# A change to a kernel

A Trainium2 kernel in raw Bass. Each change is traced through the code before it is run; then its result is given, and at the end why.

## The inputs

From the reference program:

~~~python
kernel_name = 'mk_dlrm_tower_d1_rec_r8_b0b5d6'
~~~

The reference program's inputs, by name, type and shape:

~~~text
dense_ctx: float32 [2048, 16]
ids: int32 [2048, 27]
tbl_0: float32 [1250, 128]
tbl_1: float32 [125000, 128]
tbl_2: float32 [12500, 128]
tbl_3: float32 [1000, 128]
tbl_4: float32 [1250, 128]
tbl_5: float32 [1000, 128]
tbl_6: float32 [1250, 128]
tbl_7: float32 [1250, 128]
tbl_8: float32 [1250, 128]
tbl_9: float32 [1250, 128]
tbl_10: float32 [12500, 128]
tbl_11: float32 [1250, 128]
tbl_12: float32 [1250, 128]
tbl_13: float32 [1250, 128]
tbl_14: float32 [12500, 128]
tbl_15: float32 [12500, 128]
tbl_16: float32 [12500, 128]
tbl_17: float32 [1000, 128]
tbl_18: float32 [12500, 128]
tbl_19: float32 [12500, 128]
tbl_20: float32 [1250, 128]
tbl_21: float32 [1000, 128]
tbl_22: float32 [12500, 128]
tbl_23: float32 [1250, 128]
tbl_24: float32 [1000, 128]
tbl_25: float32 [1250, 128]
tbl_26: float32 [1250, 128]
W_top1: float32 [367, 512]
b_top1: float32 [512]
W_top2: float32 [512, 256]
b_top2: float32 [256]
W_top3: float32 [256, 1]
~~~

## The kernel

This version passes the check below.

~~~python
from contextlib import ExitStack
import numpy as np
import concourse.bass as bass
from concourse import mybir
F32 = mybir.dt.float32
F32R = mybir.dt.float32r
I32 = mybir.dt.int32
U32 = mybir.dt.uint32
ALU = mybir.AluOpType
ACT = mybir.ActivationFunctionType
P = 128
BATCH = 2048
FEATURES = 27
DIM = 128
DENSE = 16
VOCAB = [1250, 125000, 12500, 1000, 1250, 1000, 1250, 1250, 1250, 1250, 12500, 1250, 1250, 1250,
         12500, 12500, 12500, 1000, 12500, 12500, 1250, 1000, 12500, 1250, 1000, 1250, 1250]
HIDDEN1, HIDDEN2 = 512, 256
N_HOT = [10] * 8
MOST_HOT, LEAST_HOT = max(N_HOT), min(N_HOT)
HOT = sorted(range(FEATURES), key=lambda f: (VOCAB[f], f))[:MOST_HOT]
COLD = [f for f in range(FEATURES) if f not in HOT] + HOT[LEAST_HOT:]
ORDER = COLD + HOT[:LEAST_HOT]
MOST_COLD = FEATURES - LEAST_HOT
CHUNKS_OF = [-(-VOCAB[f] // P) for f in HOT]
CHUNK_AT = [sum(CHUNKS_OF[:k]) for k in range(MOST_HOT)]
ALL_CHUNKS = sum(CHUNKS_OF)
MAX_CHUNKS = max(CHUNKS_OF)
WIDTHS = sorted(set(CHUNKS_OF))
TILES = BATCH // P
GROUP_TILES = 2
COLS = GROUP_TILES * P
GROUPS = TILES // GROUP_TILES
STRIPS = 4
STRIP = P // STRIPS
PAIR_COLS = FEATURES - 1
BANK_ROWS = 16
PAIR_BANKS = COLS // (STRIPS * BANK_ROWS)
TILE_BANKS = PAIR_BANKS // GROUP_TILES
FILL_RING = 4
IDS_RING = 6
ONE_HOT_RING = 20
RAW_SLOTS = 4
WARM = 10
def hot_fills(g):
    return [(k, min(2, N_HOT[g] - k)) for k in range(0, N_HOT[g], 2)]
def cold_fills(g):
    n = FEATURES - N_HOT[g]
    return [(c, min(4, n - c)) for c in range(0, n, 4)]
def order():
    steps = []
    for g in range(GROUPS):
        hot = [("hot", g, j) for j in range(len(hot_fills(g)))]
        cold = [[("cold", g, t, j) for j in range(len(cold_fills(g)))] for t in range(GROUP_TILES)]
        if g == 0:
            steps += hot[:3] + cold[0] + hot[3:] + [("pairs", g, 0)] + cold[1][:2] + [("pairs", g, 1)] + cold[1][2:]
        else:
            b = g - 1
            steps += [hot[0]] + ([("layer3", b - 1)] if b > 0 else [])
            steps += [("pairs", b, 2), hot[1], ("pairs", b, 3), hot[2]] + cold[0][:2] + [hot[3]] + cold[0][2:4]
            steps += hot[4:] + cold[0][4:] + [("layer1", b), ("pairs", g, 0)] + cold[1][:2]
            steps += [("layer2", b, 0), ("pairs", g, 1)] + cold[1][2:] + [("layer2", b, 1)]
    return steps + [("pairs", GROUPS - 1, 2), ("layer3", GROUPS - 2), ("pairs", GROUPS - 1, 3)]
STEPS = order()
def numbered(*kinds):
    return {step: n for n, step in enumerate(s for s in STEPS if s[0] in kinds)}
FILL = numbered("hot", "cold")
HOT_FILL = numbered("hot")
COLD_FILL = numbered("cold")
BANK = numbered("pairs")
NEXT_HOT = {a: b for a, b in zip(list(HOT_FILL), list(HOT_FILL)[1:])}
def halves(k):
    n = CHUNKS_OF[k]
    return (0, n // 2), (n // 2, n)
def one_hot_parts():
    found, chunk = {}, 0
    for step in HOT_FILL:
        k0, n = hot_fills(step[1])[step[2]]
        for k in range(k0, k0 + n):
            for half, (c0, c1) in enumerate(halves(k)):
                found[step, k, half] = len(found), chunk
                chunk += c1 - c0
    return found
PARTS = one_hot_parts()
PART_ENDS = [first + halves(k)[half][1] - halves(k)[half][0] for (_, k, half), (_, first) in PARTS.items()]
def runs_of(step):
    k0, n = hot_fills(step[1])[step[2]]
    widths = CHUNKS_OF[k0:k0 + n]
    return [(w, widths.index(w), widths.index(w) + widths.count(w)) for w in sorted(set(widths))]
def localised_through(n):
    return sum(len(runs_of(step)) for step in list(HOT_FILL)[:n + 1])
def parts_through(step):
    return max(number for (s, _, _), (number, _) in PARTS.items() if s == step) + 1
def parts_in_the_way(end):
    return sum(1 for last in ([0] + PART_ENDS)[:-1] if last < end - ONE_HOT_RING)
PAIRS = FEATURES * (FEATURES - 1) // 2
CHUNKS = -(-(PAIRS + DENSE) // P)
HIGH = FEATURES - STRIPS * CHUNKS
LOW_SLOTS = -(-(HIGH - 1) // STRIPS)
SLOTS = LOW_SLOTS + CHUNKS
K2 = HIDDEN1 // P
M2 = HIDDEN2 // P
MOVES = HIGH - 1
def place(i):
    strip = (i - 1) % STRIPS
    return strip, SLOTS - len(range(strip, PAIR_COLS, STRIPS)) + (i - 1) // STRIPS
def homes():
    filled = {i: i for i in range(HIGH, FEATURES)}
    found = {}
    def put(name, n, high):
        strip, slot = place(high)
        found[name] = strip, slot - LOW_SLOTS, filled[high]
        filled[high] += n
    put(0, DENSE, STRIP - DENSE)
    for low in reversed(range(1, HIGH)):
        put(low, low, min(filled, key=lambda i: (filled[i], i)))
    assert all(PAIR_COLS <= n <= STRIP for n in filled.values())
    return found
HOMES = homes()
ALL_LOWS = list(range(1, HIGH)) + [0]
def lows_of(chunk):
    return [low for low in ALL_LOWS if HOMES[low][1] == chunk]
LAST_ORDER = [2, 1, 0]
POOL_LAST_0, SP_LAST_0 = lows_of(0)[:2], lows_of(0)[2:]
def contraction_rows():
    def pair(i, j):
        hi, lo = max(ORDER[i], ORDER[j]), min(ORDER[i], ORDER[j])
        return hi * (hi - 1) // 2 + lo
    rows = [None] * (CHUNKS * P)
    for i in range(1, FEATURES):
        if i < HIGH:
            strip, chunk, first = HOMES[i]
        else:
            strip, chunk, first = place(i)[0], place(i)[1] - LOW_SLOTS, 0
        at = chunk * P + STRIP * strip + first
        rows[at:at + i] = [pair(i, j) for j in range(i)]
    strip, chunk, first = HOMES[0]
    at = chunk * P + STRIP * strip + first
    rows[at:at + DENSE] = range(PAIRS, PAIRS + DENSE)
    return rows
def wait_count(engine, semaphore, count):
    if count > 0:
        engine.wait_ge(semaphore, count)
def build(nc, ids, ids_hot, tables, dense, w1, w2, vectors_dram, out):
    with ExitStack() as ctx:
        def sb(name, shape, dtype=F32):
            return ctx.enter_context(nc.sbuf_tensor(name, shape, dtype))
        def sem(name):
            return ctx.enter_context(nc.semaphore(name))
        ids_sb = sb("ids_sb", [P, TILES * FEATURES], I32)
        rows = sb("rows", [P, GROUP_TILES, MOST_COLD, DIM])
        hot_ids = sb("hot_ids", [P, IDS_RING, 2 * COLS], I32)
        table_hi = sb("table_hi", [P, ALL_CHUNKS, DIM], F32R)
        table_lo = sb("table_lo", [P, ALL_CHUNKS, DIM], F32R)
        one_hot = sb("one_hot", [P, ONE_HOT_RING, COLS], F32R)
        first_row_int = sb("first_row_int", [P, len(WIDTHS)], I32)
        first_row = sb("first_row", [P, len(WIDTHS)])
        ident = sb("ident", [P, P])
        et = sb("et", [P, COLS, FEATURES])
        w1_sb = sb("w1_sb", [P, CHUNKS, HIDDEN1])
        w2_sb = sb("w2_sb", [P, K2, HIDDEN2])
        vectors = sb("vectors", [P, K2 + 2 * M2])
        b1_sb, b2_sb, w3_sb = vectors[:, 0:K2], vectors[:, K2:K2 + M2], vectors[:, K2 + M2:K2 + 2 * M2]
        y_row = sb("y_row", [1, COLS])
        work = sb("work", [P, max(SLOTS + K2 + M2, (RAW_SLOTS - 1) * MAX_CHUNKS * DIM // COLS), COLS])
        pair_cols = work[:, 0:SLOTS, :]
        low_cols, zt = work[:, 0:LOW_SLOTS, :], work[:, LOW_SLOTS:SLOTS, :]
        h1, h2 = work[:, SLOTS:SLOTS + K2, :], work[:, SLOTS + K2:SLOTS + K2 + M2, :]
        work_flat = work[:, :, :].rearrange("p a b -> p (a b)")
        raw = [work_flat[:, s * MAX_CHUNKS * DIM:(s + 1) * MAX_CHUNKS * DIM] for s in range(RAW_SLOTS - 1)]
        raw.append(w1_sb[:, :, :].rearrange("p a b -> p (a b)"))
        fill_ps = [ctx.enter_context(nc.psum_tensor(f"fill_ps{i}", [P, 512], F32)) for i in range(FILL_RING)]
        pair_ps = [ctx.enter_context(nc.psum_tensor(f"pair_ps{i}", [P, 512], F32)) for i in range(2)]
        mlp_ps = [ctx.enter_context(nc.psum_tensor(f"mlp_ps{i}", [P, 512], F32)) for i in range(2)]
        y_ps = mlp_ps[0][0:1, COLS:2 * COLS]
        first_ids_in = sem("first_ids_in")
        ids_in = sem("ids_in")
        rows_in = [[sem(f"rows_in{t}_{j}") for j in range(-(-MOST_COLD // 4))] for t in range(GROUP_TILES)]
        hot_ids_in = [sem(f"hot_ids_in{s}") for s in range(IDS_RING)]
        raw_in = [sem(f"raw_in{s}") for s in range(RAW_SLOTS)]
        hi_made = sem("hi_made")
        lo_made = sem("lo_made")
        hot_made = sem("hot_made")
        hot_used = sem("hot_used")
        consts = sem("consts")
        ident_ok = sem("ident_ok")
        first_row_ok = sem("first_row_ok")
        hot_ids_local = sem("hot_ids_local")
        cold_full = sem("cold_full")
        fill_moved = sem("fill_moved")
        pair_full = sem("pair_full")
        pair_moved_v = sem("pair_moved_v")
        pair_moved_a = sem("pair_moved_a")
        zt_clear = sem("zt_clear")
        z_in = sem("z_in")
        z_last_in = [sem(f"z_last_in{c}") for c in range(CHUNKS)]
        dense_in = sem("dense_in")
        w_in = sem("w_in")
        h1_full = sem("h1_full")
        h1_done = sem("h1_done")
        h2_full = sem("h2_full")
        h2_done = sem("h2_done")
        y_full = sem("y_full")
        y_done = sem("y_done")
        stored = sem("stored")
        N_W = 3
        LAST = GROUPS - 1
        block = ctx.enter_context(nc.Block())
        def complete_zt(engine, g, lows, landed):
            engine.wait_ge(pair_moved_v, (g + 1) * PAIR_BANKS)
            engine.wait_ge(pair_moved_a, (g + 1) * PAIR_BANKS)
            for low in lows:
                strip, chunk, first = HOMES[low]
                row = STRIP * strip + first
                if low == 0:
                    engine.dma_start(zt[row:row + DENSE, chunk, :],
                                     dense[:, g * COLS:(g + 1) * COLS]).then_inc(dense_in, 16)
                else:
                    from_row, slot = STRIP * place(low)[0], place(low)[1]
                    engine.dma_start(zt[row:row + low, chunk, :],
                                     low_cols[from_row:from_row + low, slot, :]).then_inc(landed, 16)
        def gathered(g, t, j):
            return 16 * sum(cold_fills(i)[j][1] for i in range(g + 1) if j < len(cold_fills(i)))
        def mlp_psum(m):
            return mlp_ps[m // 2][:, (m % 2) * COLS:(m % 2 + 1) * COLS]
        def raw_table(k):
            return raw[k % RAW_SLOTS][:, 0:CHUNKS_OF[k] * DIM].rearrange("p (c d) -> p c d", d=DIM)
        def load_hot_ids(engine, step):
            _, g, j = step
            k0, n = hot_fills(g)[j]
            slot = HOT_FILL[step] % IDS_RING
            engine.dma_start(hot_ids[:, slot, 0:n * COLS],
                             ids_hot[g, k0 * COLS:(k0 + n) * COLS].partition_broadcast(P)
                             ).then_inc(hot_ids_in[slot], 16)
        def move_pairs(engine, g, bank, strips, moved, copy):
            engine.wait_ge(pair_full, BANK["pairs", g, bank] + 1)
            for s in strips:
                frm = pair_ps[bank % 2][STRIP * s:STRIP * s + PAIR_COLS, 0:BANK_ROWS * PAIR_COLS].rearrange(
                    "p (r g) -> p g r", r=BANK_ROWS)
                at = bank // TILE_BANKS * P + s * STRIP + bank % TILE_BANKS * BANK_ROWS
                for q in range(STRIPS):
                    last = copy(pair_cols[STRIP * q:STRIP * q + PAIR_COLS, place(q + 1)[1]:, at:at + BANK_ROWS],
                                frm[:, q::STRIPS, :])
            last.then_inc(moved, 1)
        @block.sync
        def _(sp):
            def load_table(k):
                wait_count(sp, lo_made, k - RAW_SLOTS + 1)
                sp.dma_start(raw[k % RAW_SLOTS][:, 0:CHUNKS_OF[k] * DIM],
                             tables[HOT[k]].rearrange("(p c) d -> p (c d)", p=P)).then_inc(raw_in[k % RAW_SLOTS], 16)
            sp.dma_start(ids_sb[:, 0:FEATURES], ids[:, 0:FEATURES]).then_inc(first_ids_in, 16)
            for k in range(3):
                load_table(k)
            sp.dma_start(ids_sb[:, FEATURES:], ids[:, FEATURES:]).then_inc(ids_in, 16)
            for k in range(3, MOST_HOT):
                load_table(k)
            def store(g):
                sp.wait_ge(y_done, g + 1)
                sp.dma_start(out[0:1, g * COLS:(g + 1) * COLS], y_row[0:1, :]).then_inc(stored, 16)
            fills = list(HOT_FILL)
            for step in STEPS:
                if step[0] == "hot" and HOT_FILL[step] + IDS_RING < len(fills):
                    sp.wait_ge(hot_made, parts_through(step))
                    load_hot_ids(sp, fills[HOT_FILL[step] + IDS_RING])
                elif step[0] == "pairs" and step[2] == PAIR_BANKS - 1 and step[1] < LAST:
                    complete_zt(sp, step[1], ALL_LOWS, z_in)
                elif step[0] == "layer3":
                    store(step[1])
            complete_zt(sp, LAST, lows_of(2), z_last_in[2])
            complete_zt(sp, LAST, SP_LAST_0, z_in)
            store(LAST)
            sp.wait_ge(stored, 16 * GROUPS)
        @block.gpsimd
        def _(pool):
            for n, width in enumerate(WIDTHS):
                nc.gpsimd.iota(first_row_int[:, n:n + 1], pattern=[[0, 1]], base=0,
                               channel_multiplier=width).then_inc(consts, 1)
            nc.gpsimd.memset(ident[:, :], 0.0).then_inc(ident_ok, 1)
            pool.wait_ge(ident_ok, 1)
            nc.gpsimd.affine_select(out=ident[:, :], in_=ident[:, :], compare_op=ALU.not_equal, fill=1.0, base=0,
                                    pattern=[[-1, P]], channel_multiplier=1).then_inc(ident_ok, 1)
            pool.wait_ge(first_ids_in, 16)
            for g in range(GROUPS):
                for t in range(GROUP_TILES):
                    tile = g * GROUP_TILES + t
                    if tile == 1:
                        pool.wait_ge(ids_in, 16)
                    for j, (c0, n) in enumerate(cold_fills(g)):
                        if g > 0:
                            freed = ("cold", g - 1, t, min(j, len(cold_fills(g - 1)) - 1))
                            pool.wait_ge(cold_full, COLD_FILL[freed] + 1)
                        for c in range(c0, c0 + n):
                            f = COLD[c]
                            nc.gpsimd.indirect_dma_start(
                                out=rows[:, t, c, :], out_offset=None, in_=tables[f],
                                in_offset=bass.IndirectOffsetOnAxis(
                                    ap=ids_sb[:, tile * FEATURES + f:tile * FEATURES + f + 1].bitcast(U32), axis=0),
                            ).then_inc(rows_in[t][j], 16)
            complete_zt(pool, LAST, lows_of(1), z_last_in[1])
            complete_zt(pool, LAST, POOL_LAST_0, z_last_in[0])
        @block.tensor
        def _(pe):
            def fill_bank(step):
                n = FILL[step]
                wait_count(pe, fill_moved, n + 1 - FILL_RING)
                return fill_ps[n % FILL_RING]
            def transposes(step):
                _, g, t, j = step
                c0, n = cold_fills(g)[j]
                pe.wait_ge(rows_in[t][j], gathered(g, t, j))
                bank = fill_bank(step)
                for c in range(n):
                    last = nc.tensor.transpose(bank[:, c * P:(c + 1) * P], rows[:, t, c0 + c, :], ident[:, :])
                last.then_inc(cold_full, 1)
            def look_up(step):
                _, g, j = step
                k0, n = hot_fills(g)[j]
                bank = fill_bank(step)
                for k in range(k0, k0 + n):
                    if all(N_HOT[i] <= k for i in range(g)):
                        pe.wait_ge(hi_made, k + 1)
                        pe.wait_ge(lo_made, k + 1)
                    to = bank[:, (k - k0) * COLS:(k - k0 + 1) * COLS]
                    for half, (c0, c1) in enumerate(halves(k)):
                        part, first = PARTS[step, k, half]
                        pe.wait_ge(hot_made, part + 1)
                        for c in range(c0, c1):
                            hot = one_hot[:, (first + c - c0) % ONE_HOT_RING, :]
                            nc.tensor.matmul(to, table_hi[:, CHUNK_AT[k] + c, :], hot, start=(c == 0), stop=False)
                            last = nc.tensor.matmul(to, table_lo[:, CHUNK_AT[k] + c, :], hot,
                                                    start=False, stop=(c == CHUNKS_OF[k] - 1))
                        last.then_inc(hot_used, 1)
            def row_pairs(step):
                _, g, bank = step
                t = bank // TILE_BANKS
                if bank % TILE_BANKS == 0:
                    pe.wait_ge(fill_moved, 1 + max(FILL["cold", g, t, len(cold_fills(g)) - 1],
                                                   FILL["hot", g, len(hot_fills(g)) - 1]))
                wait_count(pe, pair_moved_v, BANK[step] - 1)
                wait_count(pe, pair_moved_a, BANK[step] - 1)
                for r in range(BANK_ROWS):
                    for s in range(STRIPS):
                        row = t * P + s * STRIP + bank % TILE_BANKS * BANK_ROWS + r
                        last = nc.tensor.matmul(
                            pair_ps[bank % 2][32 * s:32 * s + PAIR_COLS, r * PAIR_COLS:(r + 1) * PAIR_COLS],
                            et[:, row, 0:FEATURES - 1], et[:, row, 1:FEATURES], start=True, stop=True)
                last.then_inc(pair_full, 1)
            def layer1(g):
                if g == 0:
                    pe.wait_ge(w_in, 16 * N_W)
                pe.wait_ge(z_in, (g + 1) * (16 * MOVES))
                pe.wait_ge(dense_in, (g + 1) * 16)
                wait_count(pe, y_done, g)
                for m in range(K2):
                    for c in range(CHUNKS):
                        last = nc.tensor.matmul(mlp_psum(m), w1_sb[:, c, m * P:(m + 1) * P], zt[:, c, :],
                                                start=(c == 0), stop=(c == CHUNKS - 1))
                    if m % 2 == 1:
                        last.then_inc(h1_full, 1)
            def layer1_last():
                pe.wait_ge(fill_moved, len(FILL))
                for c in LAST_ORDER:
                    pe.wait_ge(z_last_in[c], 16 * len(lows_of(c) if c else POOL_LAST_0))
                    if c == 0:
                        pe.wait_ge(z_in, LAST * (16 * MOVES) + 16 * (len(SP_LAST_0) - 1))
                        pe.wait_ge(dense_in, 16 * GROUPS)
                    for m in range(K2):
                        last = nc.tensor.matmul(fill_ps[m][:, 0:COLS], w1_sb[:, c, m * P:(m + 1) * P], zt[:, c, :],
                                                start=(c == LAST_ORDER[0]), stop=(c == LAST_ORDER[-1]))
                        if c == LAST_ORDER[-1]:
                            last.then_inc(h1_full, 1)
            def layer2(g, m):
                for c in range(K2):
                    if m == 0:
                        done = c if g == LAST else max(c, 1)
                        pe.wait_ge(h1_done, g * K2 + done + 1)
                    last = nc.tensor.matmul(mlp_ps[m][:, 0:COLS], w2_sb[:, c, m * P:(m + 1) * P], h1[:, c, :],
                                            start=(c == 0), stop=(c == K2 - 1))
                last.then_inc(h2_full, 1)
            def layer3(g):
                for c in range(M2):
                    pe.wait_ge(h2_done, g * M2 + c + 1)
                    last = nc.tensor.matmul(y_ps, w3_sb[:, c:c + 1], h2[:, c, :],
                                            start=(c == 0), stop=(c == M2 - 1))
                last.then_inc(y_full, 1)
            pe.wait_ge(ident_ok, 2)
            for step in STEPS:
                if step[0] == "hot":
                    look_up(step)
                elif step[0] == "cold":
                    transposes(step)
                elif step[0] == "pairs":
                    row_pairs(step)
                elif step[0] == "layer1":
                    layer1(step[1])
                elif step[0] == "layer2":
                    layer2(step[1], step[2])
                else:
                    layer3(step[1])
            for _ in range(WARM):
                nc.tensor.matmul(mlp_ps[1][:, 0:COLS], w2_sb[:, 0, 0:P], h1[:, 0, :], start=True, stop=True)
            layer1_last()
            pe.wait_ge(y_done, LAST)
            for m in range(M2):
                layer2(LAST, m)
            layer3(LAST)
        @block.scalar
        def _(act):
            for step in list(HOT_FILL)[:IDS_RING]:
                load_hot_ids(act, step)
            def load_weights():
                act.wait_ge(lo_made, MOST_HOT)
                act.dma_start(w1_sb[:, :, :], w1.rearrange("(c p) n -> p c n", p=P)).then_inc(w_in, 16)
                act.dma_start(w2_sb[:, :, :], w2.rearrange("(c p) n -> p c n", p=P)).then_inc(w_in, 16)
                act.dma_start(vectors[:, :], vectors_dram).then_inc(w_in, 16)
            def make_high(k):
                act.wait_ge(raw_in[k % RAW_SLOTS], 16 * (k // RAW_SLOTS + 1))
                nc.scalar.copy(table_hi[:, CHUNK_AT[k]:CHUNK_AT[k] + CHUNKS_OF[k], :],
                               raw_table(k)).then_inc(hi_made, 1)
            def move_cold(step):
                _, g, t, j = step
                c0, n = cold_fills(g)[j]
                act.wait_ge(cold_full, COLD_FILL[step] + 1)
                nc.scalar.copy(et[:, t * P:(t + 1) * P, c0:c0 + n].rearrange("p r f -> p f r"),
                               fill_ps[FILL[step] % FILL_RING][:, 0:n * P].rearrange("p (f r) -> p f r", f=n)
                               ).then_inc(fill_moved, 1)
            def move_hot(step):
                _, g, j = step
                k0, n = hot_fills(g)[j]
                slot = ORDER.index(HOT[k0])
                if j == 0:
                    wait_count(act, pair_full, g * PAIR_BANKS)
                act.wait_ge(hot_used, parts_through(step))
                nc.scalar.copy(et[:, :, slot:slot + n].rearrange("p r f -> p f r"),
                               fill_ps[FILL[step] % FILL_RING][:, 0:n * COLS].rearrange("p (f r) -> p f r", f=n)
                               ).then_inc(fill_moved, 1)
            def relu1(g, m):
                last = g == LAST
                act.wait_ge(h1_full, g * (K2 // 2) + (m if last else m // 2) + 1)
                nc.scalar.activation(h1[:, m, :], fill_ps[m][:, 0:COLS] if last else mlp_psum(m), ACT.Relu,
                                     bias=b1_sb[:, m:m + 1]).then_inc(h1_done, 1)
            def relu2(g, m):
                act.wait_ge(h2_full, g * M2 + m + 1)
                nc.scalar.activation(h2[:, m, :], mlp_ps[m][:, 0:COLS], ACT.Relu,
                                     bias=b2_sb[:, m:m + 1]).then_inc(h2_done, 1)
            def pairs(step):
                _, g, bank = step
                if bank == 0:
                    if g == 0:
                        act.wait_ge(zt_clear, 1)
                    wait_count(act, z_in, g * (16 * MOVES))
                move_pairs(act, g, bank, (2, 3), pair_moved_a, nc.scalar.copy)
            early = []
            for k in range(4):
                make_high(k)
            for step in STEPS:
                if step[0] == "hot":
                    if step[1] == 0:
                        for k in range(2 * step[2] + 4, min(2 * step[2] + 6, MOST_HOT)):
                            make_high(k)
                    if step[1] > 0 and step[2] < 2:
                        early.append(step)
                        continue
                    move_hot(step)
                    if step == ("hot", 0, len(hot_fills(0)) - 1):
                        load_weights()
                elif step[0] == "cold":
                    move_cold(step)
                elif step[0] == "pairs":
                    pairs(step)
                    if step[2] == PAIR_BANKS - 1:
                        for filled in early:
                            move_hot(filled)
                        early = []
                elif step[0] == "layer1":
                    if step[1] == 0:
                        act.wait_ge(w_in, 16 * N_W)
                    for m in range(K2):
                        relu1(step[1], m)
                elif step[0] == "layer2":
                    relu2(step[1], step[2])
            for m in range(K2):
                relu1(LAST, m)
            for m in range(M2):
                relu2(LAST, m)
        @block.vector
        def _(dve):
            dve.wait_ge(consts, len(WIDTHS))
            nc.vector.tensor_copy(first_row[:, :], first_row_int[:, :]).then_inc(first_row_ok, 1)
            dve.wait_ge(first_row_ok, 1)
            def make_low(k):
                c0, c1 = CHUNK_AT[k], CHUNK_AT[k] + CHUNKS_OF[k]
                dve.wait_ge(raw_in[k % RAW_SLOTS], 16 * (k // RAW_SLOTS + 1))
                dve.wait_ge(hi_made, k + 1)
                nc.vector.tensor_tensor(table_lo[:, c0:c1, :], raw_table(k), table_hi[:, c0:c1, :].bitcast(F32),
                                        ALU.subtract).then_inc(lo_made, 1)
            def localise_ids(step):
                slot = HOT_FILL[step] % IDS_RING
                dve.wait_ge(hot_ids_in[slot], 16 * (HOT_FILL[step] // IDS_RING + 1))
                for width, k0, k1 in runs_of(step):
                    ids = hot_ids[:, slot, k0 * COLS:k1 * COLS]
                    n = WIDTHS.index(width)
                    nc.vector.tensor_scalar(ids.bitcast(F32), ids, first_row[:, n:n + 1], None, ALU.subtract
                                            ).then_inc(hot_ids_local, 1)
            def make_one_hots(step, k):
                slot = HOT_FILL[step] % IDS_RING
                k0 = hot_fills(step[1])[step[2]][0]
                ids = hot_ids[:, slot, (k - k0) * COLS:(k - k0 + 1) * COLS].bitcast(F32)
                dve.wait_ge(hot_ids_local, localised_through(HOT_FILL[step]))
                for half, (c0, c1) in enumerate(halves(k)):
                    part, first = PARTS[step, k, half]
                    wait_count(dve, hot_used, parts_in_the_way(first + c1 - c0))
                    for c in range(c0, c1):
                        last = nc.vector.tensor_scalar(one_hot[:, (first + c - c0) % ONE_HOT_RING, :], ids,
                                                       float(c), None, ALU.is_equal)
                    last.then_inc(hot_made, 1)
            def output(g):
                dve.wait_ge(y_full, g + 1)
                wait_count(dve, stored, 16 * g)
                nc.vector.tensor_copy(y_row[0:1, :], y_ps).then_inc(y_done, 1)
            def tables_of(step):
                k0, n = hot_fills(step[1])[step[2]]
                return range(k0, k0 + n)
            localise_ids(("hot", 0, 0))
            for step in HOT_FILL:
                if step[1] == 0:
                    for k in tables_of(step):
                        make_low(k)
                        make_one_hots(step, k)
                        if k == tables_of(step)[0]:
                            localise_ids(NEXT_HOT[step])
            dve.wait_ge(lo_made, MOST_HOT)
            nc.vector.memset(zt, 0.0).then_inc(zt_clear, 1)
            dve.wait_ge(zt_clear, 1)
            for step in STEPS:
                if step[0] == "hot" and NEXT_HOT.get(step, ("hot", 0, 0))[1] > 0:
                    following = NEXT_HOT[step]
                    for k in tables_of(following):
                        make_one_hots(following, k)
                        if k == tables_of(following)[0] and following in NEXT_HOT:
                            localise_ids(NEXT_HOT[following])
                elif step[0] == "pairs":
                    _, g, bank = step
                    if bank == 0:
                        wait_count(dve, z_in, g * (16 * MOVES))
                    move_pairs(dve, g, bank, (0, 1), pair_moved_v, nc.vector.tensor_copy)
                elif step[0] == "layer3":
                    output(step[1])
            output(LAST)
def kernel(**inputs):
    import concourse.bacc as bacc
    from concourse.bass_utils import run_bass_kernel_spmd
    nc = bacc.Bacc("TRN2", target_bir_lowering=False, num_devices=1)
    arrays = {}
    def dram(name, array):
        array = np.ascontiguousarray(array)
        arrays[name] = array
        return nc.dram_tensor(name, array.shape, mybir.dt.from_np(array.dtype), kind="ExternalInput").ap()
    def by_tile(columns):
        n = columns.shape[1]
        return columns.reshape(P, TILES, n).transpose(2, 1, 0).reshape(n, BATCH)
    ids_np = np.asarray(inputs["ids"])
    hot_np = by_tile(ids_np[:, HOT]).reshape(MOST_HOT, GROUPS, COLS).transpose(1, 0, 2).reshape(GROUPS, MOST_HOT * COLS)
    ids = dram("ids_d", ids_np.reshape(P, TILES * FEATURES))
    ids_hot = dram("ids_hot_d", hot_np)
    tables = []
    for f in range(FEATURES):
        rows = np.asarray(inputs[f"tbl_{f}"])
        if f in HOT:
            rows = np.concatenate([rows, np.zeros((-len(rows) % P, DIM), rows.dtype)])
        tables.append(dram(f"tbl_{f}_d", rows))
    dense = dram("dense_d", by_tile(np.asarray(inputs["dense_ctx"])))
    w1_np = np.zeros((CHUNKS * P, HIDDEN1), np.float32)
    for row, source in enumerate(contraction_rows()):
        if source is not None:
            w1_np[row] = inputs["W_top1"][source]
    w1 = dram("w1_d", w1_np)
    w2 = dram("w2_d", inputs["W_top2"])
    vectors = dram("vectors_d", np.concatenate(
        [np.asarray(inputs[name]).reshape(-1, P).T for name in ("b_top1", "b_top2", "W_top3")], axis=1))
    out = nc.dram_tensor("out_d", (1, BATCH), F32, kind="ExternalOutput").ap()
    build(nc, ids, ids_hot, tables, dense, w1, w2, vectors, out)
    result = run_bass_kernel_spmd(nc, [arrays], core_ids=[0])
    return np.ascontiguousarray(result.results[0]["out_d"].reshape(TILES, P).T).reshape(BATCH, 1)
~~~

## The check

Each version is built for the chip and then run in the instruction-level simulator with its race detector on. The run must end, and the outputs must be finite and agree with the reference within bounds. A version can fail by a data race, a semaphore race, a deadlock, NaN or inf, wrong values, a read of memory that it has not written, or a refusal by the build. The simulator fills memory that was never written with NaN and refuses most reads of bytes that still belong to an earlier tile.

## Change 1, to the kernel above

~~~diff
--- before.py
+++ after.py
@@ -31,6 +31,7 @@
 GROUP_TILES = 2
 COLS = GROUP_TILES * P
 GROUPS = TILES // GROUP_TILES
+LAST = GROUPS - 1
 STRIPS = 4
 STRIP = P // STRIPS
 PAIR_COLS = FEATURES - 1
@@ -41,7 +42,6 @@
 IDS_RING = 6
 ONE_HOT_RING = 20
 RAW_SLOTS = 4
-WARM = 10
 def hot_fills(g):
     return [(k, min(2, N_HOT[g] - k)) for k in range(0, N_HOT[g], 2)]
 def cold_fills(g):
@@ -59,8 +59,10 @@
             steps += [hot[0]] + ([("layer3", b - 1)] if b > 0 else [])
             steps += [("pairs", b, 2), hot[1], ("pairs", b, 3), hot[2]] + cold[0][:2] + [hot[3]] + cold[0][2:4]
             steps += hot[4:] + cold[0][4:] + [("layer1", b), ("pairs", g, 0)] + cold[1][:2]
-            steps += [("layer2", b, 0), ("pairs", g, 1)] + cold[1][2:] + [("layer2", b, 1)]
-    return steps + [("pairs", GROUPS - 1, 2), ("layer3", GROUPS - 2), ("pairs", GROUPS - 1, 3)]
+            steps += [("layer2", b, 0), ("pairs", g, 1)] + cold[1][2:]
+            if g < LAST:
+                steps.append(("layer2", b, 1))
+    return steps + [("pairs", LAST, 2), ("layer2", LAST - 1, 1), ("pairs", LAST, 3), ("layer3", LAST - 1)]
 STEPS = order()
 def numbered(*kinds):
     return {step: n for n, step in enumerate(s for s in STEPS if s[0] in kinds)}
@@ -69,6 +71,13 @@
 COLD_FILL = numbered("cold")
 BANK = numbered("pairs")
 NEXT_HOT = {a: b for a, b in zip(list(HOT_FILL), list(HOT_FILL)[1:])}
+def strips_of(engine, g, bank):
+    alone = {("dve", 1): range(STRIPS), ("act", 1): range(0)} if g == LAST else {
+        ("act", 2): range(STRIPS), ("dve", 2): range(0)}
+    shared = range(2) if engine == "dve" else range(2, STRIPS)
+    return tuple(alone.get((engine, bank), shared))
+def moved_through(engine, number):
+    return sum(1 for _, g, bank in list(BANK)[:max(number, 0)] if strips_of(engine, g, bank))
 def halves(k):
     n = CHUNKS_OF[k]
     return (0, n // 2), (n // 2, n)
@@ -100,7 +109,7 @@
 SLOTS = LOW_SLOTS + CHUNKS
 K2 = HIDDEN1 // P
 M2 = HIDDEN2 // P
-MOVES = HIGH - 1
+Z_MOVES = HIGH
 def place(i):
     strip = (i - 1) % STRIPS
     return strip, SLOTS - len(range(strip, PAIR_COLS, STRIPS)) + (i - 1) // STRIPS
@@ -118,10 +127,9 @@
     return found
 HOMES = homes()
 ALL_LOWS = list(range(1, HIGH)) + [0]
-def lows_of(chunk):
-    return [low for low in ALL_LOWS if HOMES[low][1] == chunk]
-LAST_ORDER = [2, 1, 0]
-POOL_LAST_0, SP_LAST_0 = lows_of(0)[:2], lows_of(0)[2:]
+def lows_by(engine, t):
+    movers = (("sp", "pool"), ("sp", "pool", "act"))[t]
+    return ALL_LOWS[movers.index(engine)::len(movers)]
 def contraction_rows():
     def pair(i, j):
         hi, lo = max(ORDER[i], ORDER[j]), min(ORDER[i], ORDER[j])
@@ -172,7 +180,8 @@
         fill_ps = [ctx.enter_context(nc.psum_tensor(f"fill_ps{i}", [P, 512], F32)) for i in range(FILL_RING)]
         pair_ps = [ctx.enter_context(nc.psum_tensor(f"pair_ps{i}", [P, 512], F32)) for i in range(2)]
         mlp_ps = [ctx.enter_context(nc.psum_tensor(f"mlp_ps{i}", [P, 512], F32)) for i in range(2)]
-        y_ps = mlp_ps[0][0:1, COLS:2 * COLS]
+        y_ps = [mlp_ps[0][STRIP * t:STRIP * t + 1, COLS:COLS + P] for t in range(GROUP_TILES)]
+        y_last_ps = [pair_ps[t][0:1, 0:P] for t in range(GROUP_TILES)]
         first_ids_in = sem("first_ids_in")
         ids_in = sem("ids_in")
         rows_in = [[sem(f"rows_in{t}_{j}") for j in range(-(-MOST_COLD // 4))] for t in range(GROUP_TILES)]
@@ -193,8 +202,8 @@
         pair_moved_a = sem("pair_moved_a")
         zt_clear = sem("zt_clear")
         z_in = sem("z_in")
-        z_last_in = [sem(f"z_last_in{c}") for c in range(CHUNKS)]
-        dense_in = sem("dense_in")
+        z_last_in = [sem(f"z_last_in{t}") for t in range(GROUP_TILES)]
+        z_last_by_pool = [sem(f"z_last_by_pool{t}") for t in range(GROUP_TILES)]
         w_in = sem("w_in")
         h1_full = sem("h1_full")
         h1_done = sem("h1_done")
@@ -203,22 +212,23 @@
         y_full = sem("y_full")
         y_done = sem("y_done")
         stored = sem("stored")
-        N_W = 3
-        LAST = GROUPS - 1
+        N_W = CHUNKS + 3
         block = ctx.enter_context(nc.Block())
-        def complete_zt(engine, g, lows, landed):
-            engine.wait_ge(pair_moved_v, (g + 1) * PAIR_BANKS)
-            engine.wait_ge(pair_moved_a, (g + 1) * PAIR_BANKS)
+        def wait_moved(engine, number):
+            wait_count(engine, pair_moved_v, moved_through("dve", number))
+            wait_count(engine, pair_moved_a, moved_through("act", number))
+        def complete_zt(engine, g, c0, c1, lows, landed):
+            wait_moved(engine, BANK["pairs", g, c1 // (COLS // PAIR_BANKS) - 1] + 1)
             for low in lows:
                 strip, chunk, first = HOMES[low]
                 row = STRIP * strip + first
                 if low == 0:
-                    engine.dma_start(zt[row:row + DENSE, chunk, :],
-                                     dense[:, g * COLS:(g + 1) * COLS]).then_inc(dense_in, 16)
+                    engine.dma_start(zt[row:row + DENSE, chunk, c0:c1],
+                                     dense[:, g * COLS + c0:g * COLS + c1]).then_inc(landed, 16)
                 else:
                     from_row, slot = STRIP * place(low)[0], place(low)[1]
-                    engine.dma_start(zt[row:row + low, chunk, :],
-                                     low_cols[from_row:from_row + low, slot, :]).then_inc(landed, 16)
+                    engine.dma_start(zt[row:row + low, chunk, c0:c1],
+                                     low_cols[from_row:from_row + low, slot, c0:c1]).then_inc(landed, 16)
         def gathered(g, t, j):
             return 16 * sum(cold_fills(i)[j][1] for i in range(g + 1) if j < len(cold_fills(i)))
         def mlp_psum(m):
@@ -233,6 +243,8 @@
                              ids_hot[g, k0 * COLS:(k0 + n) * COLS].partition_broadcast(P)
                              ).then_inc(hot_ids_in[slot], 16)
         def move_pairs(engine, g, bank, strips, moved, copy):
+            if not strips:
+                return
             engine.wait_ge(pair_full, BANK["pairs", g, bank] + 1)
             for s in strips:
                 frm = pair_ps[bank % 2][STRIP * s:STRIP * s + PAIR_COLS, 0:BANK_ROWS * PAIR_COLS].rearrange(
@@ -255,7 +267,7 @@
             for k in range(3, MOST_HOT):
                 load_table(k)
             def store(g):
-                sp.wait_ge(y_done, g + 1)
+                sp.wait_ge(y_done, g + (GROUP_TILES if g == LAST else 1))
                 sp.dma_start(out[0:1, g * COLS:(g + 1) * COLS], y_row[0:1, :]).then_inc(stored, 16)
             fills = list(HOT_FILL)
             for step in STEPS:
@@ -263,11 +275,13 @@
                     sp.wait_ge(hot_made, parts_through(step))
                     load_hot_ids(sp, fills[HOT_FILL[step] + IDS_RING])
                 elif step[0] == "pairs" and step[2] == PAIR_BANKS - 1 and step[1] < LAST:
-                    complete_zt(sp, step[1], ALL_LOWS, z_in)
+                    complete_zt(sp, step[1], 0, COLS, ALL_LOWS, z_in)
+                elif step == ("pairs", LAST, 1):
+                    complete_zt(sp, LAST, 0, P, lows_by("sp", 0), z_last_in[0])
+                elif step == ("pairs", LAST, PAIR_BANKS - 1):
+                    complete_zt(sp, LAST, P, COLS, lows_by("sp", 1), z_last_in[1])
                 elif step[0] == "layer3":
                     store(step[1])
-            complete_zt(sp, LAST, lows_of(2), z_last_in[2])
-            complete_zt(sp, LAST, SP_LAST_0, z_in)
             store(LAST)
             sp.wait_ge(stored, 16 * GROUPS)
         @block.gpsimd
@@ -296,8 +310,8 @@
                                 in_offset=bass.IndirectOffsetOnAxis(
                                     ap=ids_sb[:, tile * FEATURES + f:tile * FEATURES + f + 1].bitcast(U32), axis=0),
                             ).then_inc(rows_in[t][j], 16)
-            complete_zt(pool, LAST, lows_of(1), z_last_in[1])
-            complete_zt(pool, LAST, POOL_LAST_0, z_last_in[0])
+            complete_zt(pool, LAST, 0, P, lows_by("pool", 0), z_last_by_pool[0])
+            complete_zt(pool, LAST, P, COLS, lows_by("pool", 1), z_last_by_pool[1])
         @block.tensor
         def _(pe):
             def fill_bank(step):
@@ -336,8 +350,7 @@
                 if bank % TILE_BANKS == 0:
                     pe.wait_ge(fill_moved, 1 + max(FILL["cold", g, t, len(cold_fills(g)) - 1],
                                                    FILL["hot", g, len(hot_fills(g)) - 1]))
-                wait_count(pe, pair_moved_v, BANK[step] - 1)
-                wait_count(pe, pair_moved_a, BANK[step] - 1)
+                wait_moved(pe, BANK[step] - 1)
                 for r in range(BANK_ROWS):
                     for s in range(STRIPS):
                         row = t * P + s * STRIP + bank % TILE_BANKS * BANK_ROWS + r
@@ -348,8 +361,7 @@
             def layer1(g):
                 if g == 0:
                     pe.wait_ge(w_in, 16 * N_W)
-                pe.wait_ge(z_in, (g + 1) * (16 * MOVES))
-                pe.wait_ge(dense_in, (g + 1) * 16)
+                pe.wait_ge(z_in, (g + 1) * (16 * Z_MOVES))
                 wait_count(pe, y_done, g)
                 for m in range(K2):
                     for c in range(CHUNKS):
@@ -357,30 +369,41 @@
                                                 start=(c == 0), stop=(c == CHUNKS - 1))
                     if m % 2 == 1:
                         last.then_inc(h1_full, 1)
-            def layer1_last():
-                pe.wait_ge(fill_moved, len(FILL))
-                for c in LAST_ORDER:
-                    pe.wait_ge(z_last_in[c], 16 * len(lows_of(c) if c else POOL_LAST_0))
-                    if c == 0:
-                        pe.wait_ge(z_in, LAST * (16 * MOVES) + 16 * (len(SP_LAST_0) - 1))
-                        pe.wait_ge(dense_in, 16 * GROUPS)
-                    for m in range(K2):
-                        last = nc.tensor.matmul(fill_ps[m][:, 0:COLS], w1_sb[:, c, m * P:(m + 1) * P], zt[:, c, :],
-                                                start=(c == LAST_ORDER[0]), stop=(c == LAST_ORDER[-1]))
-                        if c == LAST_ORDER[-1]:
-                            last.then_inc(h1_full, 1)
+            def layer1_last(t):
+                pe.wait_ge(z_last_in[t], 16 * (Z_MOVES - len(lows_by("pool", t))))
+                pe.wait_ge(z_last_by_pool[t], 16 * len(lows_by("pool", t)))
+                for m in range(K2):
+                    for c in range(CHUNKS):
+                        last = nc.tensor.matmul(fill_ps[m][:, t * P:(t + 1) * P], w1_sb[:, c, m * P:(m + 1) * P],
+                                                zt[:, c, t * P:(t + 1) * P], start=(c == 0), stop=(c == CHUNKS - 1))
+                    last.then_inc(h1_full, 1)
             def layer2(g, m):
                 for c in range(K2):
                     if m == 0:
-                        done = c if g == LAST else max(c, 1)
-                        pe.wait_ge(h1_done, g * K2 + done + 1)
+                        pe.wait_ge(h1_done, g * K2 + max(c, 1) + 1)
                     last = nc.tensor.matmul(mlp_ps[m][:, 0:COLS], w2_sb[:, c, m * P:(m + 1) * P], h1[:, c, :],
                                             start=(c == 0), stop=(c == K2 - 1))
                 last.then_inc(h2_full, 1)
+            def layer2_last(t):
+                for m in range(M2):
+                    for c in range(K2):
+                        if m == 0:
+                            pe.wait_ge(h1_done, (LAST + t) * K2 + c + 1)
+                        last = nc.tensor.matmul(mlp_ps[m][:, t * P:(t + 1) * P], w2_sb[:, c, m * P:(m + 1) * P],
+                                                h1[:, c, t * P:(t + 1) * P], start=(c == 0), stop=(c == K2 - 1))
+                    last.then_inc(h2_full, 1)
             def layer3(g):
                 for c in range(M2):
                     pe.wait_ge(h2_done, g * M2 + c + 1)
-                    last = nc.tensor.matmul(y_ps, w3_sb[:, c:c + 1], h2[:, c, :],
+                    for t in range(GROUP_TILES):
+                        last = nc.tensor.matmul(y_ps[t], w3_sb[:, c:c + 1], h2[:, c, t * P:(t + 1) * P],
+                                                start=(c == 0), stop=(c == M2 - 1))
+                last.then_inc(y_full, 1)
+            def layer3_last(t):
+                wait_moved(pe, len(BANK))
+                for c in range(M2):
+                    pe.wait_ge(h2_done, (LAST + t) * M2 + c + 1)
+                    last = nc.tensor.matmul(y_last_ps[t], w3_sb[:, c:c + 1], h2[:, c, t * P:(t + 1) * P],
                                             start=(c == 0), stop=(c == M2 - 1))
                 last.then_inc(y_full, 1)
             pe.wait_ge(ident_ok, 2)
@@ -397,22 +420,29 @@
                     layer2(step[1], step[2])
                 else:
                     layer3(step[1])
-            for _ in range(WARM):
-                nc.tensor.matmul(mlp_ps[1][:, 0:COLS], w2_sb[:, 0, 0:P], h1[:, 0, :], start=True, stop=True)
-            layer1_last()
+            pe.wait_ge(fill_moved, len(FILL))
+            layer1_last(0)
             pe.wait_ge(y_done, LAST)
-            for m in range(M2):
-                layer2(LAST, m)
-            layer3(LAST)
+            layer2_last(0)
+            layer1_last(1)
+            layer3_last(0)
+            layer2_last(1)
+            layer3_last(1)
         @block.scalar
         def _(act):
             for step in list(HOT_FILL)[:IDS_RING]:
                 load_hot_ids(act, step)
-            def load_weights():
-                act.wait_ge(lo_made, MOST_HOT)
-                act.dma_start(w1_sb[:, :, :], w1.rearrange("(c p) n -> p c n", p=P)).then_inc(w_in, 16)
-                act.dma_start(w2_sb[:, :, :], w2.rearrange("(c p) n -> p c n", p=P)).then_inc(w_in, 16)
-                act.dma_start(vectors[:, :], vectors_dram).then_inc(w_in, 16)
+            def load_weights(step):
+                if step[0] == "cold" and step[1:3] == (0, 1) and step[3] < CHUNKS:
+                    c = step[3]
+                    act.wait_ge(lo_made, MOST_HOT)
+                    act.dma_start(w1_sb[:, c, :], w1[c * P:(c + 1) * P, :]).then_inc(w_in, 16)
+                elif step in (("hot", 1, 2), ("hot", 1, 3)):
+                    c = K2 // 2 * (step[2] - 2)
+                    act.dma_start(w2_sb[:, c:c + K2 // 2, :], w2[c * P:(c + K2 // 2) * P, :].rearrange(
+                        "(c p) n -> p c n", p=P)).then_inc(w_in, 16)
+                    if c == 0:
+                        act.dma_start(vectors[:, :], vectors_dram).then_inc(w_in, 16)
             def make_high(k):
                 act.wait_ge(raw_in[k % RAW_SLOTS], 16 * (k // RAW_SLOTS + 1))
                 nc.scalar.copy(table_hi[:, CHUNK_AT[k]:CHUNK_AT[k] + CHUNKS_OF[k], :],
@@ -435,21 +465,27 @@
                                fill_ps[FILL[step] % FILL_RING][:, 0:n * COLS].rearrange("p (f r) -> p f r", f=n)
                                ).then_inc(fill_moved, 1)
             def relu1(g, m):
-                last = g == LAST
-                act.wait_ge(h1_full, g * (K2 // 2) + (m if last else m // 2) + 1)
-                nc.scalar.activation(h1[:, m, :], fill_ps[m][:, 0:COLS] if last else mlp_psum(m), ACT.Relu,
+                act.wait_ge(h1_full, g * (K2 // 2) + m // 2 + 1)
+                nc.scalar.activation(h1[:, m, :], mlp_psum(m), ACT.Relu, bias=b1_sb[:, m:m + 1]).then_inc(h1_done, 1)
+            def relu1_last(t, m):
+                act.wait_ge(h1_full, LAST * (K2 // 2) + t * K2 + m + 1)
+                nc.scalar.activation(h1[:, m, t * P:(t + 1) * P], fill_ps[m][:, t * P:(t + 1) * P], ACT.Relu,
                                      bias=b1_sb[:, m:m + 1]).then_inc(h1_done, 1)
             def relu2(g, m):
                 act.wait_ge(h2_full, g * M2 + m + 1)
                 nc.scalar.activation(h2[:, m, :], mlp_ps[m][:, 0:COLS], ACT.Relu,
+                                     bias=b2_sb[:, m:m + 1]).then_inc(h2_done, 1)
+            def relu2_last(t, m):
+                act.wait_ge(h2_full, (LAST + t) * M2 + m + 1)
+                nc.scalar.activation(h2[:, m, t * P:(t + 1) * P], mlp_ps[m][:, t * P:(t + 1) * P], ACT.Relu,
                                      bias=b2_sb[:, m:m + 1]).then_inc(h2_done, 1)
             def pairs(step):
                 _, g, bank = step
                 if bank == 0:
                     if g == 0:
                         act.wait_ge(zt_clear, 1)
-                    wait_count(act, z_in, g * (16 * MOVES))
-                move_pairs(act, g, bank, (2, 3), pair_moved_a, nc.scalar.copy)
+                    wait_count(act, z_in, g * (16 * Z_MOVES))
+                move_pairs(act, g, bank, strips_of("act", g, bank), pair_moved_a, nc.scalar.copy)
             early = []
             for k in range(4):
                 make_high(k)
@@ -462,10 +498,10 @@
                         early.append(step)
                         continue
                     move_hot(step)
-                    if step == ("hot", 0, len(hot_fills(0)) - 1):
-                        load_weights()
+                    load_weights(step)
                 elif step[0] == "cold":
                     move_cold(step)
+                    load_weights(step)
                 elif step[0] == "pairs":
                     pairs(step)
                     if step[2] == PAIR_BANKS - 1:
@@ -479,10 +515,15 @@
                         relu1(step[1], m)
                 elif step[0] == "layer2":
                     relu2(step[1], step[2])
+            complete_zt(act, LAST, P, COLS, lows_by("act", 1), z_last_in[1])
             for m in range(K2):
-                relu1(LAST, m)
+                relu1_last(0, m)
             for m in range(M2):
-                relu2(LAST, m)
+                relu2_last(0, m)
+            for m in range(K2):
+                relu1_last(1, m)
+            for m in range(M2):
+                relu2_last(1, m)
         @block.vector
         def _(dve):
             dve.wait_ge(consts, len(WIDTHS))
@@ -517,7 +558,11 @@
             def output(g):
                 dve.wait_ge(y_full, g + 1)
                 wait_count(dve, stored, 16 * g)
-                nc.vector.tensor_copy(y_row[0:1, :], y_ps).then_inc(y_done, 1)
+                nc.vector.tensor_copy(y_row[0:1, 0:P], y_ps[0])
+                nc.vector.tensor_copy(y_row[0:1, P:COLS], y_ps[1]).then_inc(y_done, 1)
+            def output_last(t):
+                dve.wait_ge(y_full, LAST + t + 1)
+                nc.vector.tensor_copy(y_row[0:1, t * P:(t + 1) * P], y_last_ps[t]).then_inc(y_done, 1)
             def tables_of(step):
                 k0, n = hot_fills(step[1])[step[2]]
                 return range(k0, k0 + n)
@@ -542,11 +587,13 @@
                 elif step[0] == "pairs":
                     _, g, bank = step
                     if bank == 0:
-                        wait_count(dve, z_in, g * (16 * MOVES))
-                    move_pairs(dve, g, bank, (0, 1), pair_moved_v, nc.vector.tensor_copy)
-                elif step[0] == "layer3":
-                    output(step[1])
-            output(LAST)
+                        wait_count(dve, z_in, g * (16 * Z_MOVES))
+                    move_pairs(dve, g, bank, strips_of("dve", g, bank), pair_moved_v, nc.vector.tensor_copy)
+                    if bank == PAIR_BANKS - 1 and g > 0:
+                        output(g - 1)
+            dve.wait_ge(stored, 16 * LAST)
+            for t in range(GROUP_TILES):
+                output_last(t)
 def kernel(**inputs):
     import concourse.bacc as bacc
     from concourse.bass_utils import run_bass_kernel_spmd
~~~

### Trace

1. Hunks in order.
- `LAST` becomes global; `WARM` goes.
- `order()` moves `("layer2", 6, 1)` and `("layer3", 6)` at the tail.
- `strips_of` and `moved_through` are new.
- `Z_MOVES = HIGH` replaces `MOVES`; `lows_by` replaces `lows_of`.
- `y_ps` becomes two slices of `mlp_ps[0]` (partitions 0 and 32, columns 256:384). `y_last_ps` lies in `pair_ps[0]` and `pair_ps[1]`.
- Semaphores: `dense_in` goes, `z_last_in[t]` and `z_last_by_pool[t]` come, `N_W = CHUNKS + 3`.
- `complete_zt` takes columns; `move_pairs` may return early.
- SP, Pool and ACT complete the last group by tile.
- PE and ACT get per-tile last layers; weights load in pieces; DVE calls `output(g - 1)` after bank 3 of group g.

2. Constants. PAIRS = 351, so CHUNKS = ceil(367/128) = 3, HIGH = 15, LOW_SLOTS = 4, SLOTS = 7, GROUPS = 8, LAST = 7, PAIR_BANKS = 4. `ALL_LOWS` has 14 + 1 = 15 entries, and each now increments `landed` by 16, dense included. `(g + 1) * (16 * Z_MOVES)` is 240 at g=0 and 1680 at g=6, matching SP's increments exactly.

3. Pair moves. For g<7, ACT takes all of bank 2 and DVE none; for g=7, DVE takes all of bank 1 and ACT none. Does PE overwrite a bank still being read? `wait_moved(pe, BANK[step] - 1)`: for global bank 4, the first 3 banks count, giving dve 2 and act 3, so bank 2 (same `pair_ps[0]`) is drained. For global bank 31 (g=7, bank 3) the first 30 count: dve 7*3+2 = 23, act 7*4+1 = 29. DVE really has 21 increments plus banks 0 and 1; ACT has 28 plus bank 0. For bank 0, `number` is -1, which `max(number, 0)` turns into no wait. The counts agree.

4. Do the redistributed copies lose a guard? ACT waits on `zt_clear` and `z_in` at bank 0, before its bank 2; DVE waits on `z_in` at bank 0, before bank 1. The previous group's reads of `zt` on PE precede `pairs(g, 0)`, whose `pair_full` is waited for. Within a tile, columns start at `s*32 + 16*(bank%2)`, so strips never share columns. No write is left uncovered.

5. `complete_zt` by tile. `c1 // 64 - 1` gives bank 1 for c1=128 and bank 3 for 256. Tile 0's DMAs touch columns 0:128 only, while banks 2 and 3 write 128:256. Can low rows be overwritten later? Only by copies of the same columns, which the wait has completed. Landed counts: tile 0 has SP 8 and Pool 7, waits 128 and 112. Tile 1 has SP 5, Pool 5, ACT 5, waits 160 on `z_last_in[1]` (SP plus ACT) and 80 for Pool. Two queues raise `z_last_in[1]`, but the wait is for the entire final total, so no partial mixture meets it. The DMA page's warning about shared semaphores concerns intermediate values.

6. Weights. ACT issues w1 chunk c at `("cold", 0, 1, c)` for c = 0..2 (`cold_fills(0)` has 5), w2 halves at `("hot", 1, 2)` and `("hot", 1, 3)`, and vectors once: 6 DMAs, wait 96. `raw[3]` aliases `w1_sb`; each w1 load follows `act.wait_ge(lo_made, MOST_HOT)`. Steps `hot` 2 and 3 are not deferred into `early`, and both precede `layer1(0)`. ACT issues all six before its own `w_in` wait, so that cannot hang.

7. Delayed output. Can SP's store deadlock? Take g=3: SP reaches `layer3(1)` after `hot[0]` of group 3 and waits for `y_done` 2. DVE gives it after `pairs(2, 3)`. On the way DVE makes hot 1 and 2 and localises up to hot 3, whose ids were loaded earlier, six fills ahead. `output(1)` needs `y_full` 2, from PE's `layer3(1)` before `pairs(2, 2)`, and `stored` 16, from an earlier store. PE's `layer1(2)` waits for `y_done` 2, later than both. No cycle.
The tail: `output(6)` waits for `layer3(6)`, which follows `pairs(7, 3)` on PE and needs `relu2(6, 1)`, placed on ACT between banks 2 and 3. PE needs no DVE action after `output(6)` to get there. SP completes tile 1, then stores group 6; DVE waits for `stored` 112 afterwards. This ends too.

8. `layer3` interleaves two accumulation groups in one bank: start t=0, start t=1, then the c=1 pair. Does the second start clear the first? The Trainium skill's "PSUM — Partial Sum Buffer" puts a zero region at bank × written quadrants and says groups in different quadrants are independent; partitions 0 and 32 are different quadrants. M=1 outputs start at legal column tiles. DVE reads partition 32 and writes partition 0, single-input, both starting at quadrant bounds. Its first copy has no increment, but DVE is strict FIFO and the second copy carries `y_done`.

9. `mlp_ps[0]` between `layer3` and `output`: the next PE write is `layer1(g)` behind `y_done` g, or `layer2_last(0)` behind `pe.wait_ge(y_done, LAST)`. `relu2(g, 0)` has finished because `layer3` waits on `h2_done`. The reader has the bank alone.

10. Last layers, the sharpest place. `layer1_last(1)` writes `fill_ps[m][:, 128:256]` while `relu1_last(0, m)` reads columns 0:128 of that same bank. Is that a collision? PE runs `layer2_last(0)` first, waiting for `h1_done` (7)*4 + 4 = 32, so all four reads are complete. Likewise `layer2_last(1)` writes `mlp_ps[m]`, read by `relu2_last(0, m)`; `layer3_last(0)` before it waits for `h2_done` 16. Inside each layer PE writes bank m+1 while ACT reads bank m. `layer1_last(0)` itself follows `fill_moved` = len(FILL).

11. Final counts. `h1_full`: 14, then 18 and 22; ACT waits 14 + 4t + m + 1. `h1_done` ends at 36, waited as (7+t)*4 + c + 1. `h2_full` ends at 18, waited (7+t)*2 + m + 1. `y_full` is 8 and 9; `y_done` is 8 and 9, and `store(7)` waits for 9. `h1` and `h2` tile columns are disjoint; group 6's reads precede the new `h1_full` and `h2_full` on PE.

12. `y_last_ps`: PE waits `wait_moved(pe, len(BANK))` before writing `pair_ps[0]`. DVE reads `pair_ps[0]` while PE later writes `pair_ps[1]`, another bank. `output_last` overwrites `y_row` only after `stored` 112. Names: `strips_of` uses `LAST` and `STRIPS`, both defined above; `vectors` and `w2` slices have matching shapes. The removed warm matmuls carried no semaphore.

13. Weighing. No fault survived. The riskiest new access is the write by `layer1_last(1)` into banks ACT has just read; it is closed by `pe.wait_ge(h1_done, (LAST + t) * K2 + c + 1)` in `layer2_last(0)`. Residual risk lies in the interleaved `y_ps` groups and the SP/ACT semaphore. The forecast is that the version passes.

Verdict before the run: it passes the check (chance of passing: 87 in 100).

### Result

The version passed the check. It also gave the right result on a Trainium2 chip.

## Why change 1 passed

A near version failed with a data race:

~~~text
PsumBankConflict: PSUM bank conflict (core 0): PE WRITE(mlp_ps0) and the earlier DVE READ(mlp_ps0) both use PSUM bank 6, partitions 0-31, and nothing orders them: the earlier instruction is DVE instruction #1001 and engine PE is only synchronized with DVE instructions through #1000.
Prior Instruction I-7794 : DVE TensorCopy wait:S[stored]>=96 out=[dt.float32@y_row_set:[[256, 1], [1, 128]]] in=[dt.float32@mlp_ps0_set+256:[[512, 1], [1, 128]]] 
[cut]
~~~

From that version to this one:

~~~diff
--- before.py
+++ after.py
@@ -182,4 +182,5 @@
         mlp_ps = [ctx.enter_context(nc.psum_tensor(f"mlp_ps{i}", [P, 512], F32)) for i in range(2)]
         y_ps = [mlp_ps[0][STRIP * t:STRIP * t + 1, COLS:COLS + P] for t in range(GROUP_TILES)]
+        y_last_ps = [pair_ps[t][0:1, 0:P] for t in range(GROUP_TILES)]
         first_ids_in = sem("first_ids_in")
         ids_in = sem("ids_in")
@@ -400,7 +401,8 @@
                 last.then_inc(y_full, 1)
             def layer3_last(t):
+                wait_moved(pe, len(BANK))
                 for c in range(M2):
                     pe.wait_ge(h2_done, (LAST + t) * M2 + c + 1)
-                    last = nc.tensor.matmul(y_ps[t], w3_sb[:, c:c + 1], h2[:, c, t * P:(t + 1) * P],
+                    last = nc.tensor.matmul(y_last_ps[t], w3_sb[:, c:c + 1], h2[:, c, t * P:(t + 1) * P],
                                             start=(c == 0), stop=(c == M2 - 1))
                 last.then_inc(y_full, 1)
@@ -421,7 +423,7 @@
             pe.wait_ge(fill_moved, len(FILL))
             layer1_last(0)
+            pe.wait_ge(y_done, LAST)
             layer2_last(0)
             layer1_last(1)
-            pe.wait_ge(y_done, LAST)
             layer3_last(0)
             layer2_last(1)
@@ -561,5 +563,5 @@
             def output_last(t):
                 dve.wait_ge(y_full, LAST + t + 1)
-                nc.vector.tensor_copy(y_row[0:1, t * P:(t + 1) * P], y_ps[t]).then_inc(y_done, 1)
+                nc.vector.tensor_copy(y_row[0:1, t * P:(t + 1) * P], y_last_ps[t]).then_inc(y_done, 1)
             def tables_of(step):
                 k0, n = hot_fills(step[1])[step[2]]
~~~

The change is easiest to break where `mlp_ps[0]` passes from DVE back to PE. `output(6)` now runs after DVE's `("pairs", LAST, 3)` copies and reads `y_ps` at columns 256 on of that bank. PE's next write there is `layer2_last(0)`, columns 0:128 on all partitions.

The deciding rule comes from the message and the PSUM page alike: two engines may not use one bank and quadrant unordered, whatever the columns. `pe.wait_ge(y_done, LAST)` before `layer2_last(0)` orders them, since the seventh `y_done` rides on the second copy of `output(6)`.

The near version had that wait after `layer1_last(1)`. Its message names a DVE copy with `stored` >= 96, which is 16 * 6, so `output(6)`, reading `mlp_ps0_set+256`. The PE instruction is cut; it is likely a matmul of `layer2_last(0)`.

That version also let `output_last(0)` read `y_ps[0]` in the bank that `layer2_last(1)` writes, with no wait between them (not run as a separate case). `y_last_ps` moves those outputs to `pair_ps`, guarded by `wait_moved(pe, len(BANK))`, and tile 1 takes the other bank. The version passed the simulator and gave the right result on the chip.

The trace in hindsight. The forecast was right. Step 9 decided it: it names `layer2_last(0)` behind `pe.wait_ge(y_done, LAST)` as the next PE writer of `mlp_ps[0]`, the order the near version lacked. Step 12 covers the move to `pair_ps`. Step 13 ranked the `fill_ps` reuse as riskiest, while the near run failed at `mlp_ps0`. Recounted against the code: 23 and 29 moves before the last bank, 128 and 112, then 160 and 80 for the landed copies, 96 for the weights, 36, 18 and 9 at the end. The pass settles, for this check, the doubts left on the interleaved `y_ps` groups and on `z_last_in[1]` raised by SP and ACT; the chip result agrees.

To carry over. When an evacuation is delayed or a last layer is split by tile, list for each PSUM bank the other engine's last read and the next PE write, and find a completion wait between them even where the columns differ.
